# A change to a kernel

A Trainium2 kernel in raw Bass. Each change is traced through the code before it is run; then its result is given, and at the end why.

## The inputs

From the reference program:

~~~python
kernel_name = 'mk_adaln_d1_jaxref_r8_eb1c79'
~~~

The reference program's inputs, by name, type and shape:

~~~text
L0_attn_hidden_states: float32 [2, 512, 512]
L0_attn_Wq: float32 [4096, 512]
L0_attn_bq: float32 [4096]
L0_attn_Wk: float32 [1024, 512]
L0_attn_bk: float32 [1024]
L0_attn_Wv: float32 [1024, 512]
L0_attn_bv: float32 [1024]
L0_attn_Wo: float32 [512, 4096]
L0_attn_M: float32 [8, 128, 128]
L0_attn_z: float32 [8, 128]
L0_ffn_base_W: float32 [512, 512]
L0_ffn_base_b: float32 [512]
L0_ffn_router_W: float32 [15, 512]
L0_ffn_router_b: float32 [15]
L0_ffn_A: float32 [8, 16, 512]
L0_ffn_B: float32 [8, 512, 16]
L0_ffn_expert_map: int32 [15]
L0_c: float32 [2, 512]
L0_wmod: float32 [512, 3072]
~~~

## The kernel

This version passes the check below. Parts that the changes do not touch are left out, as marked.

~~~python
from contextlib import ExitStack
import concourse.bass as bass
from concourse import mybir
F32 = mybir.dt.float32
F32R = mybir.dt.float32r
I32 = mybir.dt.int32
ALU = mybir.AluOpType
ACT = mybir.ActivationFunctionType
AX = mybir.AxisListType
P = 128
B, S, HID = 2, 512, 512
HEADS, D = 8, 128
G = 4
KC = HID // P
TILES = B * S // P
TPB = TILES // B
UNITS = B * HEADS
E, R = 8, 16
NR = 2 * E - 1
ER = E * R
FW = HID + ER + NR + 1
FH = FW // 2
FB = HID - FH
EPS_DEN = 1e-6
EPS_LN = 1e-5
GATE_MIN = 0.25
SCALING = 2.0
RING = 3
SLOT = G * HID
# ... lines 30 to 37 stand in the diff
            return ctx.enter_context(nc.sbuf_tensor(name, shape, dt))
        def sem(name):
            return ctx.enter_context(nc.semaphore(name))
        x_sb = sb("x_sb", [P, TILES, HID])
        hn = sb("hn", [P, 2, HID])
        hfull = sb("hfull", [P, 2, HID])
        HT = sb("HT", [P, B, 2, KC, S], F32R)
        WQ = sb("WQ", [P, 2, HEADS, KC, D], F32R)
        sig, ql = [], []
# ... lines 47 to 53 left out
        MW = [MW_hi, nc.alloc_sbuf_tensor_at("MW_lo", [P, HEADS, HID], F32R, offset=at)]
        ring = sb("ring", [P, RING, SLOT])
        mT = sb("mT", [P, HEADS, D])
        lb_hi = sb("lb_hi", [P, HID], F32R)
        ident = sb("ident", [P, P])
        zcol = sb("zcol", [P, HEADS, 32])
        rfull = sb("rfull", [P, S])
# ... lines 61 to 66 stand in the diff
        pick_b = sb("pick_b", [P, 2], F32R)
        msk = sb("msk", [P, 8])
        sct = sb("sct", [P, KC, 32])
        cin = sb("cin", [P, KC, B])
# ... lines 71 to 73 left out
        mods = sb("mods", [P, 4, KC, B])
        stat = sb("stat", [P, TILES, 2, 6])
        mv = sb("mv", [P, 2, TILES, 2])
        rs = sb("rs", [P, 2, 6, TILES])
        mapi = sb("mapi", [P, NR], I32)
        mapf = sb("mapf", [P, NR])
        oneh = sb("oneh", [P, E, NR])
# ... lines 81 to 86 stand in the diff
        WQf = WQ[:, :, :, :, :].rearrange("p l h k d -> p (l h k d)")
        qhi = [HTf[:, 0, :].rearrange("p (h s) -> p h s", h=HEADS),
               WQf[:, 0:HEADS * S].rearrange("p (h s) -> p h s", h=HEADS)]
        h2 = HTf[:, 1, 0:2 * 2 * HID].rearrange("p (a l k t) -> p a l k t", a=2, l=2, k=KC)
# ... lines 91 to 99 left out
        bank = [ctx.enter_context(nc.psum_tensor(f"bank{i}", [P, 512], F32)) for i in range(8)]
        ps_main = [bank[0], bank[1]]
        ps_den = bank[2]
        ps_bc = [bank[3], bank[4]]
        ps_t = [bank[5], bank[6]]
        ps_h = bank[3:7]
# ... lines 106 to 116 stand in the diff
        bias_in = sem("bias_in")
        const = sem("const")
        ec_ready, silu_ready = sem("ec_ready"), sem("silu_ready")
        setup = sem("setup")
        mask_ready, zcol_ready, brow_ready = sem("mask_ready"), sem("zcol_ready"), sem("brow_ready")
        mod_done, mrow_ready, modT_done, mods_ready = sem("mod_done"), sem("mrow_ready"), sem("modT_done"), sem("mods_ready")
# ... lines 123 to 134 stand in the diff
        fwh_ready, fwl_ready, lbh_ready, lbl_ready = sem("fwh_ready"), sem("fwl_ready"), sem("lbh_ready"), sem("lbl_ready")
        o_done, og_ready, x2_ready = sem("o_done"), sem("og_ready"), sem("x2_ready")
        fr_done, f_done, rmax_ready, rexp_ready, route, hw_ready = sem("fr_done"), sem("f_done"), sem("rmax_ready"), sem("rexp_ready"), sem("route"), sem("hw_ready")
        hwT_done, hwh_ready, hwl_ready, l_done = sem("hwT_done"), sem("hwh_ready"), sem("hwl_ready"), sem("l_done")
# ... lines 139 to 141 left out
        def slot(name):
            return item[name] % RING
# ... lines 144 to 146 left out
        def _(sp):
# ... lines 148 to 159 left out
            def load(name):
# ... lines 161 to 165 left out
                if name.startswith("mod"):
                    src = wmod_d[MODS[i][1]]
                elif name.startswith("wq"):
                    src = wq_d[i]
                elif name.startswith("wo"):
                    src = wo_d[i]
                elif name.startswith("fw"):
                    dst = dst[:, 0:2 * FW].rearrange("p (k n) -> p k n", k=2)[:, :, 0:FW - 1]
                    src = fw_d[:, 2 * i:2 * i + 2, :]
# ... lines 175 to 181 stand in the diff
            for t in range(TPB):
# ... lines 183 to 193 stand in the diff
            for name in ITEMS[4:]:
                load(name)
            for t in range(TILES):
                sp.wait_ge(res_ready, t + 1)
# ... lines 198 to 200 left out
        def _(pool):
# ... lines 202 to 220 left out
            def wq_lo(h):
                pool.wait_ge(wqh_ready, h + 1)
                src = ring[:, slot(f"wq{h // 4}"), :].rearrange("p (h n) -> p h n", h=4)[:, h % 4, :]
                hi, lo = (WQ[:, l, h, :, :].rearrange("p k d -> p (k d)") for l in range(2))
                pool.tensor_tensor(lo, src, hi.bitcast(F32), ALU.subtract).then_inc(wql_pool, 1)
            def q_split(n):
                b, h = divmod(n, HEADS)
                if h == 1:
                    pool.wait_ge(q_done, HEADS * (b + 1))
                pool.wait_ge(qn_ready, n + 1)
                pool.tensor_scalar(qhi[b][:, h, :], sig[b][:, h, :], 1.0, 1.0, ALU.mult, ALU.mult).then_inc(qh_pool, 1)
# ... lines 232 to 237 stand in the diff
                pool.tensor_tensor(w[:, 0:2 * HID], w[:, 0:2 * HID], w[:, 2 * HID:4 * HID], ALU.add).then_inc(woa_ready, 1)
                pool.wait_ge(woa_ready, h + 1)
                pool.tensor_tensor(wosum[:, h, :], w[:, 0:HID], w[:, HID:2 * HID], ALU.add).then_inc(wos_ready, 1)
# ... lines 241 to 252 left out
            for i in range(2):
                landed(pool, f"fw{i}")
                src = ring[:, slot(f"fw{i}"), 0:2 * FW].rearrange("p (k n) -> p k n", k=2)[:, :, 0:FW - 1]
                pool.tensor_scalar(fhi[:, 2 * i:2 * i + 2, 0:FW - 1], src, 1.0, 1.0, ALU.mult, ALU.mult).then_inc(fwh_ready, 1)
            landed(pool, "lb")
            pool.tensor_scalar(lbs[0], ring[:, slot("lb"), 0:HID], 1.0, 1.0, ALU.mult, ALU.mult).then_inc(lbh_ready, 1)
            for k in range(KC):
                pool.wait_ge(fwh_ready, k // 2 + 1)
                raw = ring[:, slot(f"fw{k // 2}"), 0:2 * FW].rearrange("p (k n) -> p k n", k=2)[:, k % 2, 0:FW - 1]
                pool.tensor_tensor(flo(k)[:, 0:FW - 1], raw, fhi[:, k, 0:FW - 1].bitcast(F32),
                                   ALU.subtract).then_inc(fwl_ready, 1)
# ... lines 264 to 269 stand in the diff
            act.wait_ge(c_in, 16)
            act.activation(ce[:, 0, :, :], cin[:, :, :], ACT.Exp, scale=-1.0).then_inc(ec_ready, 1)
            def mod_evac(i):
# ... lines 273 to 278 left out
            def modulate(n, layer, b, k, dst, src):
                return act.activation(dst, src, ACT.Identity, bias=mods[:, 2 * layer, k, b:b + 1],
                                      scale=mods[:, 2 * layer + 1, k, b:b + 1])
            def ln1_chunk(n):
# ... lines 283 to 295 stand in the diff
                act.wait_ge(t_done, n + 1)
                act.wait_ge(mods_ready, 4)
                act.wait_ge(lo_ready, n - 1)
                if t >= 2:
                    act.wait_ge(f_done, t - 1)
# ... lines 301 to 307 stand in the diff
                act.wait_ge(q_done, u + 1)
                if u == 0:
                    act.wait_ge(bq_ready, 1)
# ... lines 311 to 315 left out
                act.activation(et[:, u % 2, :], et[:, u % 2, :], ACT.Exp, scale=-1.0).then_inc(e_ready, 1)
            def q_hi(n):
                b, h = divmod(n, HEADS)
                if h == 0:
# ... lines 320 to 361 stand in the diff
            def step(ins):
                steps[0] += 1
                ins.then_inc(setup, 1)
                dve.wait_ge(setup, steps[0])
# ... lines 366 to 370 left out
            def stats(n, layer, t):
                dve.bn_stats(stat[:, t, layer, :], x_sb[:, t, :]).then_inc(st_ready, 1)
                dve.wait_ge(st_ready, 2 * n + 1)
                dve.bn_aggr(mv[:, layer, t, :], stat[:, t, layer, :]).then_inc(st_ready, 1)
            def rsqrt(n, layer, lo, hi):
                v, hv, y, t = (rs[:, layer, i, lo:hi] for i in (0, 1, 2, 3))
                step(dve.tensor_scalar(v, mv[:, layer, lo:hi, 1], EPS_LN, None, ALU.add))
                step(dve.tensor_scalar(hv, v, -0.5, None, ALU.mult))
                step(dve.tensor_scalar(t.bitcast(I32), v.bitcast(I32), 1, None, ALU.logical_shift_right))
                step(dve.tensor_scalar(y.bitcast(I32), t.bitcast(I32), -1.0, float(0x5F3759DF), ALU.mult, ALU.add))
                for i in range(3):
                    if hi - lo == 1:
                        step(dve.scalar_tensor_tensor(out=t, in0=y, scalar=hv, in1=y, op0=ALU.mult, op1=ALU.mult))
                    else:
                        step(dve.tensor_tensor(t, y, y, ALU.mult))
                        step(dve.tensor_tensor(t, t, hv, ALU.mult))
                    ins = dve.scalar_tensor_tensor(out=y, in0=t, scalar=1.5, in1=y, op0=ALU.add, op1=ALU.mult)
                    if i < 2:
                        step(ins)
                ins.then_inc(newton, 1)
                dve.wait_ge(newton, n + 1)
            def apply(n, layer, t):
                if n >= TPB:
                    dve.wait_ge(t_done, n - 1)
                dve.tensor_scalar(ln_tile(n), x_sb[:, t, :], mv[:, layer, t, 0:1], rs[:, layer, 2, t:t + 1],
                                  ALU.subtract, ALU.mult).then_inc(hn_ready, 1)
# ... lines 397 to 408 stand in the diff
                src = ring[:, slot(f"wq{h // 4}"), :].rearrange("p (h n) -> p h n", h=4)[:, h % 4, :]
                hi, lo = (WQ[:, l, h, :, :].rearrange("p k d -> p (k d)") for l in range(2))
                dve.tensor_tensor(lo, src, hi.bitcast(F32), ALU.subtract).then_inc(wql_ready, 1)
            def mod_finish(i, n):
                dve.wait_ge(modT_done, n + 1)
                src = mod_bank([0, 1, 4, 5][i]).rearrange("p (k q r) -> p k r q", k=KC, q=4)[:, :, 0:B, :]
                dst = mods[:, i, :, :]
# ... lines 416 to 420 left out
            def gate_finish(n):
                dve.wait_ge(gate_done, n + 1)
                src = gate_bank(n)
                g, b = divmod(n, 2)
                dst = gates[:, g, b, :]
                tmp = rfull[:, :]
                step(dve.tensor_scalar(dst, src[:, :], 0.0, 0.5, ALU.is_ge, ALU.subtract))
                step(dve.scalar_tensor_tensor(out=tmp, in0=src[:, :], scalar=4.0, in1=dst, op0=ALU.mult, op1=ALU.mult))
                dve.scalar_tensor_tensor(out=dst, in0=tmp, scalar=2.0 * GATE_MIN, in1=dst, op0=ALU.max,
                                         op1=ALU.mult).then_inc(gate_ready, 1)
            def sig_q(u):
                b, h = divmod(u, HEADS)
# ... lines 433 to 453 stand in the diff
                dve.tensor_tensor(ql[b][:, h, :], sig[b][:, h, :], qhi[b][:, h, :].bitcast(F32), ALU.subtract).then_inc(ql_ready, 1)
            def mw_lo(h):
                dve.wait_ge(mwh_ready, h + 1)
                dve.tensor_tensor(MW[1][:, h, :], ps_t[h % 2][:, :], MW[0][:, h, :].bitcast(F32), ALU.subtract).then_inc(mwl_ready, 1)
# ... lines 458 to 466 left out
            for a in range(2):
                step(dve.tensor_tensor(pick[:, 4 * a:4 * a + 4], idq[:, :, a], idq[:, :, a + 2], ALU.add))
            step(dve.tensor_reduce(msk[:, 2:3], idq[:, :, 2:4], AX.XY, ALU.add))
            step(dve.tensor_scalar(msk[:, 0:1], msk[:, 2:3], -1.0, None, ALU.mult))
            step(dve.tensor_scalar(msk[:, 1:2], ident[:, 32:33], -1.0, None, ALU.mult))
# ... lines 472 to 489 stand in the diff
            for u in range(UNITS):
                for h in FOLD_STEPS.get(u - 1, ()):
# ... lines 492 to 517 stand in the diff
                    dve.scalar_tensor_tensor(out=brow[:, :], in0=brow[:, :].bitcast(F32), scalar=msk[:, 1:2], in1=braw,
                                             op0=ALU.mult, op1=ALU.add).then_inc(brow_ready, 1)
                    dve.wait_ge(brow_ready, 1)
                if u == 2:
                    dve.wait_ge(z_in, 16)
                    dve.wait_ge(const, 4)
# ... lines 524 to 542 stand in the diff
                dve.tensor_tensor(et[:, 0, :], ps_main[t % 2][:, :], gates[:, 0, b, :], ALU.mult).then_inc(og_ready, 1)
                dve.wait_ge(og_ready, t + 1)
                dve.tensor_tensor(x_sb[:, t, :], et[:, 0, :], x_sb[:, t, :], ALU.add).then_inc(x2_ready, 1)
# ... lines 546 to 550 left out
            def route_weights(t):
# ... lines 552 to 554 left out
                step(dve.reciprocal(sms[:, t % 2, 0, 2:3], sms[:, t % 2, 0, 1:2]))
                step(dve.max(top8, ex))
                step(dve.match_replace(rest, top8, ex, 0.0))
                step(dve.tensor_tensor(top, ex, rest, ALU.subtract))
# ... lines 559 to 565 stand in the diff
                                  w8s.unsqueeze(2).broadcast_to([P, E, R]), ALU.mult).then_inc(hw_ready, 1)
            def hw_lo(t):
                dve.wait_ge(hwh_ready, t + 1)
                dve.tensor_tensor(hwT[:, 1, :], ps_mod[:, 0:P], hwT[:, 0, :].bitcast(F32), ALU.subtract).then_inc(hwl_ready, 1)
            def ffn_out(t):
                b = t // TPB
                dve.wait_ge(l_done, t + 1)
                dve.tensor_tensor(et[:, 1, 0:FH], ps_ffn[t % 2][0][:, 0:FH], gates[:, 1, b, 0:FH], ALU.mult).then_inc(fg_ready, 1)
                dve.tensor_tensor(et[:, 1, FH:HID], ps_ffn[t % 2][1][:, 0:FB], gates[:, 1, b, FH:HID], ALU.mult).then_inc(fg_ready, 1)
# ... lines 575 to 580 stand in the diff
                if s < TILES:
# ... lines 582 to 607 stand in the diff
                landed(pe, f"mod{i}")
                if i == 0:
                    pe.wait_ge(silu_ready, 1)
# ... lines 611 to 617 stand in the diff
                                    skip_group_check=True)
                ins.then_inc(mod_done, 1)
            def mod_transpose(i):
                pe.wait_ge(mrow_ready, i + 1)
                for k in range(KC):
                    ins = pe.transpose(mod_bank(i)[:, k * P:(k + 1) * P], mod_row(i)[:, k * P:(k + 1) * P], ident[:, :])
                ins.then_inc(modT_done, 1)
            def gate_rows(n, i):
                pe.wait_ge(mrow_ready, i + 1)
# ... lines 627 to 640 stand in the diff
                    ins = pe.transpose(ps_h[k][:, (t % TPB) * P:(t % TPB + 1) * P], ln_tile(t)[:, k * P:(k + 1) * P],
                                       ident[:, :])
                ins.then_inc(t_done, 1)
            def ln2_transpose(t):
                pe.wait_ge(hn_ready, TILES + t + 1)
# ... lines 646 to 697 stand in the diff
                          stop=True).then_inc(mw_done, 1)
            def project(t, heads):
                b, tt = divmod(t, TPB)
# ... lines 701 to 711 stand in the diff
                        lhs = (qhi if a == 0 else ql)[b][:, h, cols]
                        ins = pe.matmul(ps_main[t % 2][:, :], lhs, MW[w][:, h, :],
                                        start=(h == 0 and a == 0 and w == 0), stop=(h == HEADS - 1 and a == 1))
                if heads[-1] == HEADS - 1:
                    ins.then_inc(o_done, 1)
            def ffn(t):
                pe.wait_ge(lo_ready, TILES + t + 1)
# ... lines 719 to 724 stand in the diff
                    pe.wait_ge(fg_ready, 2 * (t - 1))
                if t == 0:
                    pe.wait_ge(brow_ready, 1)
                for half in (1, 0):
                    dst = ps_ffn[t % 2][half][:, 0:FH]
                    cols = slice(half * FH, (half + 1) * FH)
                    pe.matmul(dst, pick_b[:, 0:1].broadcast_to([P, P]), brow[:, cols], start=True, stop=False)
                    for k in range(KC):
                        pe.matmul(dst, h2[:, t % 2, 0, k, :], fhi[:, k, cols], start=False, stop=False)
                        pe.matmul(dst, h2[:, t % 2, 0, k, :], flo(k)[:, cols], start=False, stop=False)
                        ins = pe.matmul(dst, h2[:, t % 2, 1, k, :], fhi[:, k, cols], start=False, stop=(k == KC - 1))
                    ins.then_inc(fr_done if half else f_done, 1)
            def hw_transpose(t):
                pe.wait_ge(hw_ready, t + 1)
                if t == 0:
                    pe.wait_ge(mods_ready, 4)
                else:
                    pe.wait_ge(hwl_ready, t)
                pe.transpose(ps_mod[:, 0:P], hw, ident[:, :]).then_inc(hwT_done, 1)
            def lora(t):
                pe.wait_ge(hwl_ready, t + 1)
                if t == 0:
                    pe.wait_ge(lbl_ready, 1)
                for dst, cols in ((ps_ffn[t % 2][0][:, 0:FH], slice(0, FH)), (ps_ffn[t % 2][1][:, 0:FB], slice(FH, HID))):
                    for a, w in ((0, 0), (0, 1), (1, 0)):
# ... lines 750 to 770 stand in the diff
                for h in FOLD_STEPS.get(u, ()):
                    fold(h)
                if 10 <= u < 14:
                    spread(2 * (u - 10))
                    spread(2 * (u - 10) + 1)
                if u in (9, 11):
# ... lines 777 to 802 stand in the diff
    import numpy as np
    import concourse.bacc as bacc
# ... lines 805 to 836 left out
~~~

## The check

Each version is built for the chip and then run in the instruction-level simulator with its race detector on. The run must end, and the outputs must be finite and agree with the reference within bounds. A version can fail by a data race, a semaphore race, a deadlock, NaN or inf, wrong values, a read of memory that it has not written, or a refusal by the build. The simulator fills memory that was never written with NaN and refuses most reads of bytes that still belong to an earlier tile.

## Change 1, to the kernel above

~~~diff
--- before.py
+++ after.py
@@ -30,8 +30,8 @@
 MODS = [("sa", 0), ("ca", 1), ("ga", 2), ("gb", 5), ("sb", 3), ("cb", 4)]
 MOD_STEPS = {2: 2, 5: 3, 9: 4, 11: 5}
 FOLD_STEPS = {8: (0, 1), 9: (2,), 10: (3,), 11: (4,), 12: (5,), 13: (6,), 14: (7,)}
-ITEMS = ["mod0", "mod1", "wq0", "wq1", "mod2", "mod3", "wo0", "wo1", "wo2", "wo3", "mod4", "wo4", "wo5", "mod5",
-         "wo6", "wo7", "fw0", "fw1", "lb"]
+ITEMS = ["mod0", "mod1", "wq0", "wq1", "mod2", "wo0", "mod3", "wo1", "wo2", "wo3", "wo4", "mod4", "wo5", "wo6",
+         "mod5", "wo7", "fw0", "fw1", "lb"]
 def build(nc, x_d, c_d, wmod_d, wq_d, bq_d, z_d, wo_d, m_d, fw_d, lb_d, bb_d, rb_d, map_d, out_d):
     with ExitStack() as ctx:
         def sb(name, shape, dt=F32):
@@ -61,6 +61,7 @@
         rrow = sb("rrow", [P, S], F32R)
         gates = sb("gates", [P, 2, B, HID])
         mrow = sb("mrow", [P, HID])
+        rden_hi = sb("rden_hi", [P, TPB, 4, 2], F32R)
         et = sb("et", [P, 2, S])
         brow = sb("brow", [P, FW], F32R)
         pick = sb("pick", [P, HEADS], F32R)
@@ -81,6 +82,8 @@
         sm = sb("sm", [P, 2, 4, 16])
         sms = sb("sms", [P, 2, 4, 8])
         wt = sb("wt", [P, E, NR])
+        rden = wt[:, :, :].rearrange("p e r -> p (e r)")[:, 0:TPB * HEADS] \
+            .rearrange("p (c j a) -> p c j a", c=TPB, j=4)
         hw = rfull[:, 0:ER]
         hwT = rrow[:, 0:2 * P].rearrange("p (l t) -> p l t", l=2)
         HTf = HT[:, :, :, :, :].rearrange("p b l k s -> p b (l k s)")
@@ -106,11 +109,13 @@
         ps_mod = bank[7]
         ps_ffn = [[bank[5], bank[6]], [bank[3], bank[4]]]
         def mod_bank(i):
-            return (ps_den if i == 1 else ps_mod)[:, :]
+            return (ps_den if i in (1, 3) else ps_mod)[:, :]
         def mod_row(i):
             return (rfull if i == 1 else mrow)[:, :]
         def gate_bank(n):
-            return ps_mod if n % 2 else ps_den
+            return ps_mod if n in (1, 2) else ps_den
+        def bc_bank(n):
+            return (ps_t if n in (10, 11) else ps_bc)[n % 2]
         x_in = [sem(f"x_in{t}") for t in range(TILES)]
         ring_in = [sem(f"ring_in{s}") for s in range(RING)]
         c_in, z_in, bq_in, m_in, map_in = sem("c_in"), sem("z_in"), sem("bq_in"), sem("m_in"), sem("map_in")
@@ -123,12 +128,13 @@
         gate_done, gate_ready = sem("gate_done"), sem("gate_ready")
         gate_tmp = sem("gate_tmp")
         st_ready, newton = sem("st_ready"), sem("newton")
-        full_first = sem("full_first")
+        full_dve = sem("full_dve")
         hn_ready, t_done, full_ready, hi_ready, lo_ready = sem("hn_ready"), sem("t_done"), sem("full_ready"), sem("hi_ready"), sem("lo_ready")
         wq_first = sem("wq_first")
         wqh_ready, wql_ready, wql_pool = sem("wqh_ready"), sem("wql_ready"), sem("wql_pool")
         q_done, neg_ready, e_ready, bq_ready, sig_ready = sem("q_done"), sem("neg_ready"), sem("e_ready"), sem("bq_ready"), sem("sig_ready")
-        den_done, r_ready, rrow_ready = sem("den_done"), sem("r_ready"), sem("rrow_ready")
+        den_done, den_sb, denT_done = sem("den_done"), sem("den_sb"), sem("denT_done")
+        rfull_zero, r_ready, rT_done, rrow_ready = sem("rfull_zero"), sem("r_ready"), sem("rT_done"), sem("rrow_ready")
         bc_done, qn_ready, qh_act, qh_pool = sem("bc_done"), sem("qn_ready"), sem("qh_act"), sem("qh_pool")
         ql_ready, ql_pool = sem("ql_ready"), sem("ql_pool")
         woa_ready, wos_ready, mw_done, mwh_ready, mwl_ready = sem("woa_ready"), sem("wos_ready"), sem("mw_done"), sem("mwh_ready"), sem("mwl_ready")
@@ -175,7 +181,6 @@
                 else:
                     dst, src = dst[:, 0:HID], lb_d
                 if name == "wq0":
-                    sp.dma_start(dst[:, 0:KC * D], src[:, 0:KC * D]).then_inc(wq_first, 16)
                     dst, src = dst[:, KC * D:SLOT], src[:, KC * D:SLOT]
                 sp.dma_start(dst, src).then_inc(ring_in[n % RING], 16)
             sp.dma_start(cin[:, :, :], c_d).then_inc(c_in, 16)
@@ -183,11 +188,12 @@
                 sp.dma_start(x_sb[:, t, :], x_d[t]).then_inc(x_in[t], 16)
             load("mod0")
             load("mod1")
+            sp.dma_start(ring[:, slot("wq0"), 0:KC * D], wq_d[0][:, 0:KC * D]).then_inc(wq_first, 16)
+            for t in range(TPB, TILES):
+                sp.dma_start(x_sb[:, t, :], x_d[t]).then_inc(x_in[t], 16)
             load("wq0")
             sp.dma_start(bqs[:, 0, :], bq_d).then_inc(bq_in, 16)
             sp.dma_start(zin[:, :], z_d).then_inc(z_in, 16)
-            for t in range(TPB, TILES):
-                sp.dma_start(x_sb[:, t, :], x_d[t]).then_inc(x_in[t], 16)
             load("wq1")
             sp.dma_start(mT[:, :, :], m_d).then_inc(m_in, 16)
             sp.dma_start(mapi[:, :], map_d.broadcast_to([P, NR])).then_inc(map_in, 16)
@@ -232,6 +238,11 @@
                 pool.wait_ge(qh_pool, n // 2 + 1)
                 pool.tensor_tensor(ql[b][:, h, :], sig[b][:, h, :], qhi[b][:, h, :].bitcast(F32),
                                    ALU.subtract).then_inc(ql_pool, 1)
+            def q_lo(n):
+                b, h = divmod(n, HEADS)
+                pool.wait_ge(qh_act, n // 2 + 1)
+                pool.tensor_tensor(ql[b][:, h, :], sig[b][:, h, :], qhi[b][:, h, :].bitcast(F32),
+                                   ALU.subtract).then_inc(ql_pool, 1)
             def wo_sum(h):
                 landed(pool, f"wo{h}")
                 w = ring[:, slot(f"wo{h}"), :]
@@ -264,6 +275,7 @@
             pool.wait_ge(lbh_ready, 1)
             pool.tensor_tensor(lbs[1], ring[:, slot("lb"), 0:HID], lbs[0].bitcast(F32), ALU.subtract).then_inc(lbl_ready, 1)
             for n in range(HEADS + 1, UNITS, 2):
+                q_lo(n - 1)
                 q_split(n)
         @block.scalar
         def _(act):
@@ -283,13 +295,11 @@
                 b, k = divmod(n, KC)
                 act.wait_ge(t_done, TPB * (b + 1))
                 act.wait_ge(mods_ready, 2)
-                if n == 0:
-                    modulate(n, 0, b, k, HT[:, b, 0, k, :], ps_h[k][:, :]).then_inc(hi_ready, 1)
+                act.wait_ge(lo_ready, n - 1)
+                modulate(n, 0, b, k, hfull[:, n % 2, :], ps_h[k][:, :]).then_inc(full_ready, 1)
+                if b == 0:
                     return
-                if n >= 2:
-                    act.wait_ge(lo_ready, n - 1)
-                modulate(n, 0, b, k, hfull[:, n % 2, :], ps_h[k][:, :]).then_inc(full_ready, 1)
-                act.wait_ge(full_ready, n)
+                act.wait_ge(full_ready, n - 1)
                 act.activation(HT[:, b, 0, k, :], hfull[:, n % 2, :], ACT.Copy).then_inc(hi_ready, 1)
             def ln2_tile(t):
                 n = TILES + t
@@ -301,7 +311,7 @@
                 for k in range(KC):
                     ins = modulate(n, 1, t // TPB, k, hfull[:, n % 2, k * P:(k + 1) * P], ps_den[:, k * P:(k + 1) * P])
                 ins.then_inc(full_ready, 1)
-                act.wait_ge(full_ready, n)
+                act.wait_ge(full_ready, n - 1)
                 act.activation(h2[:, t % 2, 0, :, :].rearrange("p k t -> p (k t)"), hfull[:, n % 2, :],
                                ACT.Copy).then_inc(hi_ready, 1)
             def exp_q(u):
@@ -320,42 +330,64 @@
                     act.wait_ge(q_done, HEADS * (b + 1))
                 act.wait_ge(qn_ready, n + 1)
                 act.activation(qhi[b][:, h, :], sig[b][:, h, :], ACT.Copy).then_inc(qh_act, 1)
+            def den_rows(b):
+                act.wait_ge(den_done, 2 * b + 2)
+                if b == 0:
+                    act.wait_ge(t_done, TILES)
+                act.activation(hn[:, 0, :], ps_den[:, :], ACT.Copy).then_inc(den_sb, 1)
+            def r_rows(b):
+                act.wait_ge(rT_done, b + 1)
+                if b == 1:
+                    act.wait_ge(bc_done, HEADS)
+                act.activation(rrow[:, :], ps_den[:, :], ACT.Copy).then_inc(rrow_ready, 1)
             def mw_hi(h):
                 act.wait_ge(mw_done, h + 1)
                 act.activation(MW[0][:, h, :], ps_t[h % 2][:, :], ACT.Copy).then_inc(mwh_ready, 1)
+            def hw_hi(t):
+                act.wait_ge(hwT_done, t + 1)
+                if t >= 1:
+                    act.wait_ge(l_done, t)
+                act.activation(hwT[:, 0, :], ps_mod[:, 0:P], ACT.Copy).then_inc(hwh_ready, 1)
+            def route_exp(t):
+                act.wait_ge(rmax_ready, t + 1)
+                act.activation(sm[:, t % 2, 0, 0:NR], ps_ffn[t % 2][1][:, FB + ER:FB + ER + NR], ACT.Exp,
+                               bias=sms[:, t % 2, 0, 0:1], accum_out=sms[:, t % 2, 0, 1:2]).then_inc(rexp_ready, 1)
             mod_evac(0)
             mod_evac(1)
-            for n in range(KC):
-                ln1_chunk(n)
+            act.wait_ge(t_done, TPB)
+            act.wait_ge(mods_ready, 2)
+            for k in range(KC):
+                modulate(k, 0, 0, k, HT[:, 0, 0, k, :], ps_h[k][:, :]).then_inc(hi_ready, 1)
+            ln1_chunk(2)
+            ln1_chunk(3)
             for u in range(UNITS):
+                if u == 9:
+                    den_rows(0)
                 if u in MOD_STEPS:
                     mod_evac(MOD_STEPS[u])
                 for h in FOLD_STEPS.get(u - 1, ()):
                     mw_hi(h)
+                if u == 10:
+                    r_rows(0)
                 exp_q(u)
-                if u == 5:
-                    ln1_chunk(KC)
-                if 5 <= u < 8:
-                    ln1_chunk(u)
+                if 3 <= u < 7:
+                    ln1_chunk(u + 1)
                 if 11 <= u < 15:
                     q_hi(2 * (u - 11))
             for s in range(TILES + 3):
-                if s in (1, 2, 3):
-                    q_hi(6 + 2 * s)
-                if s == 3:
-                    q_hi(14)
-                if 0 <= s - 3 < TILES:
-                    act.wait_ge(hwT_done, s - 2)
-                    if s - 3 >= 1:
-                        act.wait_ge(l_done, s - 3)
-                    act.activation(hwT[:, 0, :], ps_mod[:, 0:P], ACT.Copy).then_inc(hwh_ready, 1)
+                if s in (0, 1):
+                    (den_rows, r_rows)[s](1)
+                if s in (2, 3):
+                    q_hi(4 * s)
+                    q_hi(4 * s + 2)
+                if 0 <= s - 3 and s < TILES:
+                    hw_hi(s - 3)
                 if 0 <= s - 1 < TILES:
                     ln2_tile(s - 1)
                 if 0 <= s - 2 < TILES:
-                    t = s - 2
-                    act.wait_ge(rmax_ready, t + 1)
-                    act.activation(sm[:, t % 2, 0, 0:NR], ps_ffn[t % 2][1][:, FB + ER:FB + ER + NR], ACT.Exp,
-                                   bias=sms[:, t % 2, 0, 0:1], accum_out=sms[:, t % 2, 0, 1:2]).then_inc(rexp_ready, 1)
+                    route_exp(s - 2)
+                if s >= TILES:
+                    hw_hi(s - 3)
         @block.vector
         def _(dve):
             steps = [0]
@@ -397,12 +429,14 @@
             def split_lo(n, dst):
                 dve.wait_ge(hi_ready, n + 1)
                 dve.tensor_tensor(dst[1], hfull[:, n % 2, :], dst[0].bitcast(F32), ALU.subtract).then_inc(lo_ready, 1)
-            def ln1_full_first():
-                dve.wait_ge(hi_ready, 1)
-                dve.tensor_scalar(hfull[:, 0, :], ps_h[0][:, :], mods[:, 1, 0, 0:1], mods[:, 0, 0, 0:1],
-                                  ALU.mult, ALU.add).then_inc(full_first, 1)
-                dve.wait_ge(full_first, 1)
+            def ln1_full(k):
+                dve.wait_ge(hi_ready, k + 1)
+                dve.tensor_scalar(hfull[:, k, :], ps_h[k][:, :], mods[:, 1, k, 0:1], mods[:, 0, k, 0:1],
+                                  ALU.mult, ALU.add).then_inc(full_dve, 1)
+                dve.wait_ge(full_dve, k + 1)
             def ln1_lo(n):
+                if n in (2, 3):
+                    dve.wait_ge(full_ready, n - 1)
                 split_lo(n, [HT[:, n // KC, l, n % KC, :] for l in range(2)])
             def wq_lo(h):
                 dve.wait_ge(wqh_ready, h + 1)
@@ -433,21 +467,20 @@
                 dve.wait_ge(e_ready, u + 1)
                 dve.scalar_tensor_tensor(out=sig[b][:, h, :], in0=ps_main[u % 2][:, :], scalar=bqs[:, 1, h:h + 1],
                                          in1=et[:, u % 2, :], op0=ALU.add, op1=ALU.max).then_inc(sig_ready, 1)
-            def recip(b, half):
-                cols = slice(half * S // 2, (half + 1) * S // 2)
-                dve.wait_ge(den_done, 2 * b + 2)
-                step(dve.tensor_scalar(rfull[:, cols], ps_den[:, cols], EPS_DEN, None, ALU.add))
-                step(dve.reciprocal(rfull[:, cols], rfull[:, cols]))
-                if half == 1:
-                    if b == 1:
-                        dve.wait_ge(bc_done, HEADS)
-                    step(dve.tensor_scalar(rrow[:, :], rfull[:, :], 1.0, None, ALU.mult))
-                    dve.scalar_tensor_tensor(out=rrow[:, :], in0=rrow[:, :].bitcast(F32), scalar=msk[:, 0:1],
-                                             in1=rfull[:, :], op0=ALU.mult, op1=ALU.add).then_inc(rrow_ready, 1)
+            def recip(b):
+                dve.wait_ge(denT_done, b + 1)
+                r, hi = rden, rden_hi[:, :, :, :]
+                dst = rfull[:, :].rearrange("p (c j i) -> p c j i", c=TPB, j=4)
+                step(dve.tensor_scalar(r, ps_den[:, :].rearrange("p (c j i) -> p c j i", c=TPB, j=4)[:, :, :, 0:2],
+                                       EPS_DEN, None, ALU.add))
+                step(dve.reciprocal(r, r))
+                step(dve.tensor_scalar(hi, r, 1.0, None, ALU.mult))
+                dve.tensor_scalar(dst[:, :, :, 0:2], hi.bitcast(F32), 1.0, None, ALU.mult).then_inc(r_ready, 1)
+                dve.tensor_tensor(dst[:, :, :, 2:4], r, hi.bitcast(F32), ALU.subtract).then_inc(r_ready, 1)
             def q_norm(n):
                 b, h = divmod(n, HEADS)
                 dve.wait_ge(bc_done, n + 1)
-                dve.tensor_tensor(sig[b][:, h, :], sig[b][:, h, :], ps_bc[n % 2][:, :], ALU.mult).then_inc(qn_ready, 1)
+                dve.tensor_tensor(sig[b][:, h, :], sig[b][:, h, :], bc_bank(n)[:, :], ALU.mult).then_inc(qn_ready, 1)
             def q_lo(n):
                 b, h = divmod(n, HEADS)
                 dve.wait_ge(qh_act, n // 2 + 1)
@@ -472,18 +505,19 @@
             for b in range(B):
                 step(dve.tensor_reduce(msk[:, 4 + b:5 + b], idq[:, :, b], AX.X, ALU.add))
             dve.tensor_tensor(pick_b[:, 0:1], ident[:, 0:1], ident[:, 32:33], ALU.add).then_inc(mask_ready, 1)
+            for t in (4, 5):
+                dve.wait_ge(x_in[t], 16)
+                stats(t, 0, t)
             wq_lo(0)
             mod_finish(0, 0)
             mod_finish(1, 1)
             dve.wait_ge(mods_ready, 2)
-            ln1_full_first()
-            ln1_lo(0)
-            ln1_lo(1)
-            wq_lo(1)
+            for k in range(2):
+                ln1_full(k)
+                ln1_lo(k)
             ln1_lo(2)
             ln1_lo(3)
-            wq_lo(2)
-            wq_lo(3)
+            wq_lo(1)
             dve.wait_ge(bq_in, 16)
             step(dve.tensor_scalar(bqs[:, 1, :], bqs[:, 0, :], 1.0, None, ALU.add))
             dve.tensor_scalar(bqs[:, 2, :], bqs[:, 0, :], -1.0, None, ALU.mult).then_inc(bq_ready, 1)
@@ -492,26 +526,33 @@
                     mw_lo(h)
                 if u in (10, 12):
                     mod_finish(u // 2 - 3, u // 2 - 3)
-                if u in (9, 10):
-                    recip(0, u - 9)
-                if u in (0, 1):
-                    for t in (TPB + 2 * u, TPB + 2 * u + 1):
-                        dve.wait_ge(x_in[t], 16)
-                        stats(t, 0, t)
-                if u == 2:
-                    dve.wait_ge(st_ready, 2 * TILES)
-                    rsqrt(1, 0, TPB, TILES)
-                if u in (3, 4):
-                    apply(2 * u - 2, 0, 2 * u - 2)
-                    apply(2 * u - 1, 0, 2 * u - 1)
-                if u in (6, 7):
-                    gate_finish(u - 4)
+                if u in (1, 2):
+                    apply(2 * u + 2, 0, 2 * u + 2)
+                    apply(2 * u + 3, 0, 2 * u + 3)
+                if u == 6:
+                    gate_finish(2)
+                if u == 7:
+                    gate_finish(3)
+                if u == 8:
+                    dve.wait_ge(gate_ready, 2 * B)
+                    dve.memset(rfull[:, :], 0.0).then_inc(rfull_zero, 1)
+                    dve.wait_ge(rfull_zero, 1)
+                if u == 9:
+                    recip(0)
                 if 11 <= u < 15:
                     q_norm(2 * (u - 11))
                     q_norm(2 * (u - 11) + 1)
                 if 12 <= u:
                     q_lo(2 * (u - 12))
                 sig_q(u)
+                if u == 0:
+                    for t in (6, 7):
+                        dve.wait_ge(x_in[t], 16)
+                        stats(t, 0, t)
+                    dve.wait_ge(st_ready, 2 * TILES)
+                    rsqrt(1, 0, TPB, TILES)
+                if u in (0, 1):
+                    wq_lo(u + 2)
                 if u == 1:
                     dve.wait_ge(bias_in, 64)
                     step(dve.tensor_scalar(brow[:, :], braw, 1.0, None, ALU.mult))
@@ -524,19 +565,15 @@
                     for a in range(2):
                         dve.tensor_copy(zcol[:, 4 * a:4 * a + 4, a::2],
                                         zin[:, 4 * a:4 * a + 4].unsqueeze(2).broadcast_to([P, 4, 16])).then_inc(zcol_ready, 1)
+                if 3 <= u < 7:
+                    ln1_lo(u + 1)
                 if u in (3, 4):
                     gate_finish(u - 3)
-                if u == 5:
-                    ln1_lo(KC)
-                if 5 <= u < 8:
-                    ln1_lo(u)
                 if u == 8:
                     dve.wait_ge(map_in, 16)
                     step(dve.tensor_copy(mapf[:, :], mapi[:, :]))
                     for e in range(E):
                         step(dve.tensor_scalar(oneh[:, e, :], mapf[:, :], float(e), None, ALU.is_equal))
-            recip(1, 0)
-            recip(1, 1)
             def attn_out(t):
                 b = t // TPB
                 dve.wait_ge(o_done, t + 1)
@@ -559,7 +596,9 @@
                 step(dve.tensor_tensor(wt[:, :, :], oneh[:, :, :], top.unsqueeze(1).broadcast_to([P, E, NR]), ALU.mult))
                 step(dve.tensor_reduce(w8, wt[:, :, :], AX.X, ALU.add))
                 step(dve.tensor_scalar(w8s, w8, sms[:, t % 2, 0, 2:3], SCALING, ALU.mult, ALU.mult))
-                if t >= 1:
+                if t == 0:
+                    dve.wait_ge(rT_done, B)
+                else:
                     dve.wait_ge(hwT_done, t)
                 dve.tensor_tensor(hw.rearrange("p (e r) -> p e r", e=E),
                                   ps_ffn[t % 2][1][:, FB:FB + ER].rearrange("p (e r) -> p e r", e=E),
@@ -575,6 +614,8 @@
                 dve.wait_ge(fg_ready, 2 * t + 2)
                 dve.tensor_tensor(x_sb[:, t, :], et[:, 1, :], x_sb[:, t, :], ALU.add).then_inc(res_ready, 1)
             for s in range(TILES + 3):
+                if s == 0:
+                    recip(1)
                 if s == 3:
                     q_norm(14)
                     q_norm(15)
@@ -582,26 +623,29 @@
                     attn_out(s)
                     stats(TILES + s, 1, s)
                     dve.wait_ge(st_ready, 2 * (TILES + s + 1))
-                if 0 <= s - 3 < TILES:
+                if 0 <= s - 3 and s < TILES:
                     hw_lo(s - 3)
                 if s < TILES:
                     rsqrt(2 + s, 1, s, s + 1)
                     apply(TILES + s, 1, s)
-                if s < 3:
-                    q_norm(8 + 2 * s)
-                    q_norm(9 + 2 * s)
                 if 0 <= s - 1 < TILES:
                     split_lo(TILES + s - 1, [h2[:, (s - 1) % 2, l, :, :].rearrange("p k t -> p (k t)") for l in range(2)])
-                if s in (1, 2, 3):
-                    q_lo(6 + 2 * s)
-                if s == 3:
-                    q_lo(14)
+                for n in {1: (8, 9, 10, 11), 2: (12, 13)}.get(s, ()):
+                    q_norm(n)
                 if 0 <= s - 2 < TILES:
                     route_max(s - 2)
-                if 0 <= s - 3 < TILES:
+                if 0 <= s - 3 and s <= TILES:
+                    if s == TILES:
+                        hw_lo(s - 3)
                     ffn_out(s - 3)
+                if s == TILES + 1:
+                    hw_lo(s - 3)
                 if 0 <= s - 2 < TILES:
                     route_weights(s - 2)
+                if s > TILES:
+                    if s == TILES + 2:
+                        hw_lo(s - 3)
+                    ffn_out(s - 3)
         @block.tensor
         def _(pe):
             def mod_rows(i):
@@ -611,7 +655,7 @@
                 if i in (2, 5):
                     pe.wait_ge(mods_ready, {2: 1, 5: 3}[i])
                 if i in (3, 4):
-                    pe.wait_ge(gate_ready, {3: B, 4: 2 * B}[i])
+                    pe.wait_ge(gate_ready, {3: 1, 4: 3}[i])
                 w = ring[:, slot(f"mod{i}"), :].rearrange("p (k n) -> p k n", k=KC)
                 for k in range(KC):
                     ins = pe.matmul(mod_bank(i)[32 * k:32 * k + 32, :], sct[:, k, :], w[:, k, :], start=True, stop=True,
@@ -627,14 +671,16 @@
                 if n == 0:
                     pe.wait_ge(mask_ready, 1)
                     pe.wait_ge(mods_ready, 2)
+                if n == 2:
+                    pe.wait_ge(gate_ready, 2)
                 b = n % 2
                 pe.matmul(gate_bank(n)[:, :], msk[:, 4 + b:5 + b].broadcast_to([P, P]), mrow[:, :], start=True,
                           stop=True).then_inc(gate_done, 1)
             def ln1_transpose(t):
                 pe.wait_ge(hn_ready, t + 1)
                 if t >= TPB:
-                    pe.wait_ge(full_first, 1)
-                    pe.wait_ge(full_ready, KC - 1)
+                    pe.wait_ge(full_dve, 2)
+                    pe.wait_ge(full_ready, KC - 2)
                 if t == 0:
                     pe.wait_ge(const, 3)
                 for k in range(KC):
@@ -646,52 +692,62 @@
                 if t == 0:
                     pe.wait_ge(rrow_ready, 2)
                 else:
-                    pe.wait_ge(full_ready, TILES + t - 1)
+                    pe.wait_ge(full_ready, TILES + t - 2)
                 for k in range(KC):
                     ins = pe.transpose(ps_den[:, k * P:(k + 1) * P], ln_tile(TILES + t)[:, k * P:(k + 1) * P], ident[:, :])
                 ins.then_inc(t_done, 1)
-            def query(u):
+            def query(u, half):
                 b, h = divmod(u, HEADS)
-                if u < HEADS // 2:
-                    pe.wait_ge(wql_ready, h + 1)
-                elif u < HEADS:
-                    pe.wait_ge(wql_pool, h - HEADS // 2 + 1)
-                if u >= 2:
-                    pe.wait_ge(sig_ready, u - 1)
-                n = 0
+                if half == 0:
+                    if u < HEADS // 2:
+                        pe.wait_ge(wql_ready, h + 1)
+                    elif u < HEADS:
+                        pe.wait_ge(wql_pool, h - HEADS // 2 + 1)
+                    if u >= 2:
+                        pe.wait_ge(sig_ready, u - 1)
                 for k in range(KC):
                     if h == 0:
-                        pe.wait_ge(lo_ready, KC * b + k + 1)
-                    for w, a in ((0, 0), (0, 1), (1, 0)):
-                        ins = pe.matmul(ps_main[u % 2][:, :], WQ[:, w, h, k, :], HT[:, b, a, k, :],
-                                        start=(n == 0), stop=(n == 3 * KC - 1))
-                        n += 1
-                ins.then_inc(q_done, 1)
+                        pe.wait_ge(lo_ready if half else hi_ready, KC * b + k + 1)
+                    for w in range(1 if half else 2):
+                        ins = pe.matmul(ps_main[u % 2][:, :], WQ[:, w, h, k, :], HT[:, b, half, k, :],
+                                        start=(half == 0 and k == 0 and w == 0), stop=(half == 1 and k == KC - 1))
+                if half == 1:
+                    ins.then_inc(q_done, 1)
             def den(b, a):
                 pe.wait_ge(sig_ready, HEADS * b + 4 * a + 4)
                 if a == 0:
                     if b == 0:
                         pe.wait_ge(zcol_ready, 2)
-                        pe.wait_ge(gate_ready, 3)
+                        pe.wait_ge(gate_ready, 4)
                     else:
                         pe.wait_ge(rrow_ready, 1)
                 for j in range(4):
                     ins = pe.matmul(ps_den[32 * j:32 * j + 32, :], zcol[:, 4 * a + j, :], sig[b][:, 4 * a + j, :],
                                     start=(a == 0), stop=(a == 1), skip_group_check=True)
                 ins.then_inc(den_done, 1)
+            def den_transpose(b):
+                pe.wait_ge(den_sb, b + 1)
+                for c in range(TPB):
+                    ins = pe.transpose(ps_den[:, c * P:(c + 1) * P], hn[:, 0, c * P:(c + 1) * P], ident[:, :])
+                ins.then_inc(denT_done, 1)
+            def r_transpose(b):
+                pe.wait_ge(r_ready, 2 * b + 2)
+                for c in range(TPB):
+                    ins = pe.transpose(ps_den[:, c * P:(c + 1) * P], rfull[:, c * P:(c + 1) * P], ident[:, :])
+                ins.then_inc(rT_done, 1)
             def spread(n):
                 b, h = divmod(n, HEADS)
                 if h == 0:
                     pe.wait_ge(rrow_ready, b + 1)
-                if n >= 2:
-                    pe.wait_ge(qn_ready, n - 1)
-                pe.matmul(ps_bc[n % 2][:, :], pick[:, h:h + 1].broadcast_to([P, P]), rrow[:, :], start=True,
+                if n >= 2 and n not in (10, 11):
+                    pe.wait_ge(qn_ready, n - 3 if n in (12, 13) else n - 1)
+                pe.matmul(bc_bank(n)[:, :], pick[:, h:h + 1].broadcast_to([P, P]), rrow[:, :], start=True,
                           stop=True).then_inc(bc_done, 1)
             def fold(h):
                 pe.wait_ge(wos_ready, h + 1)
                 if h == 0:
                     pe.wait_ge(m_in, 16)
-                    pe.wait_ge(full_ready, TILES - 1)
+                    pe.wait_ge(full_ready, TILES - 2)
                 if h >= 2:
                     pe.wait_ge(mwl_ready, h - 1)
                 pe.matmul(ps_t[h % 2][:, :], mT[:, h, :], wosum[:, h, :], start=True,
@@ -701,11 +757,14 @@
                 if heads[0] == 0:
                     if t == 0:
                         pe.wait_ge(mwl_ready, HEADS)
+                        pe.wait_ge(sig_ready, UNITS - 1)
+                    if t == 1:
                         pe.wait_ge(sig_ready, UNITS)
                     if t >= 2:
                         pe.wait_ge(og_ready, t - 1)
-                    pe.wait_ge(ql_ready, HEADS // 2 * (b + 1))
-                    pe.wait_ge(ql_pool, HEADS // 2 * (b + 1))
+                    if b == 0:
+                        pe.wait_ge(ql_ready, HEADS // 2)
+                    pe.wait_ge(ql_pool, HEADS // 2 + HEADS * b)
                 cols = slice(tt * P, (tt + 1) * P)
                 for h in heads:
                     for a, w in ((0, 0), (0, 1), (1, 0)):
@@ -719,6 +778,7 @@
                 if t == 0:
                     pe.wait_ge(fwl_ready, KC)
                     pe.wait_ge(const, 8)
+                    pe.wait_ge(qn_ready, 12)
                 if t == 1:
                     pe.wait_ge(qn_ready, UNITS)
                 if t >= 2:
@@ -750,21 +810,28 @@
                         ins = pe.matmul(dst, hwT[:, a, :], lbs[w][:, cols], start=False, stop=True, skip_group_check=True)
                 ins.then_inc(l_done, 1)
             mod_rows(0)
-            for t in range(TPB):
-                ln1_transpose(t)
+            ln1_transpose(0)
+            ln1_transpose(1)
             mod_rows(1)
             mod_transpose(0)
+            ln1_transpose(2)
+            ln1_transpose(3)
             mod_transpose(1)
             for u in range(UNITS):
-                query(u)
+                query(u, 0)
+                if u == 9:
+                    den_transpose(0)
+                if u == 10:
+                    r_transpose(0)
+                query(u, 1)
                 if u in (2, 5):
                     gate_rows(u // 3 * 2, u // 3 + 2)
                     gate_rows(u // 3 * 2 + 1, u // 3 + 2)
                 if u + 1 in MOD_STEPS:
                     mod_rows(MOD_STEPS[u + 1])
-                if u in (3, 4):
-                    ln1_transpose(2 * u - 2)
-                    ln1_transpose(2 * u - 1)
+                if u in (1, 2):
+                    ln1_transpose(2 * u + 2)
+                    ln1_transpose(2 * u + 3)
                 if u == 8:
                     den(0, 0)
                     den(0, 1)
@@ -777,26 +844,30 @@
                     mod_transpose(u // 2)
                 if u == 13:
                     den(1, 0)
-            den(1, 1)
             first, last = range(0, HEADS // 2), range(HEADS // 2, HEADS)
             for s in range(TILES + 3):
                 if s < TILES:
                     project(s, first)
+                    if s == 0:
+                        den(1, 1)
+                    if s == 1:
+                        r_transpose(1)
                     if s == 3:
                         spread(14)
                         spread(15)
                     project(s, last)
-                    if s < 3:
-                        spread(8 + 2 * s)
-                        spread(9 + 2 * s)
-                if s == TILES:
-                    ffn(s - 2)
+                    if s == 0:
+                        den_transpose(1)
+                    for n in {1: (8, 9, 10, 11), 2: (12, 13)}.get(s, ()):
+                        spread(n)
                 if 0 <= s - 1 < TILES:
                     ln2_transpose(s - 1)
-                if 0 <= s - 3 < TILES:
+                if 0 <= s - 3 and s < TILES:
                     hw_transpose(s - 3)
-                if 0 <= s - 2 < TILES and s != TILES:
+                if 0 <= s - 2 < TILES:
                     ffn(s - 2)
+                if s >= TILES:
+                    hw_transpose(s - 3)
                 if 0 <= s - 3 < TILES:
                     lora(s - 3)
 def kernel(**inputs):
~~~

### Trace

1. Hunks in order.
- ITEMS is reordered from item 5 on.
- `rden_hi` (128 bytes per partition) is added, and `rden` is laid over the first 32 of `wt`'s 120 floats.
- `mod_bank(3)` becomes ps_den, `gate_bank` is permuted, and `bc_bank` gives 10 and 11 to ps_t.
- Semaphores change: `full_dve`, `den_sb`, `denT_done`, `rfull_zero`, `rT_done`.
- SP moves x tiles 4..7 earlier. Pool gains `q_lo`.
- ACT: ln1 chunks, full_ready counts, `den_rows`, `r_rows`, tail order.
- DVE: `ln1_full`, a transposed `recip`, moved stats/apply, tail order.
- PE: mod/gate waits, split `query`, the two new transposes, spread/project/ffn waits, tail order.

2. Ring. Slots become wq1:0, mod2:1, wo0:2, mod3:0, wo1:1, wo2:2, wo3:0, wo4:1, mod4:2, wo5:0, wo6:1, mod5:2, wo7:0, fw0:1, fw1:2, lb:0. `slot(name)` follows. Could PE stall for ever at `mod_rows(5)` after query 10? mod5 is issued after wo6, whose slot needs wo4 consumed by Pool's `wo_sum(4)`. That sum needs only its own load. The release code in `load` and Pool's middle order are left out, so this closes only as far as printed. The wq_first piece goes to the unused slot 2, and wq0's remainder to disjoint columns.

3. full_ready. Chunks 0 and 1 do not count on it. Chunks 2 and 3 give 1 and 2, chunks 4..7 give 3..6, and LN2 n=8 gives 7. So `wait_ge(full_ready, n - 1)` is exact everywhere. `ln1_transpose(4)` waits full_dve 2 and full_ready 2, so all four ps_h banks are drained. fold(0) waits 6, which is chunk 7. `ln2_transpose(1)` waits 7, which is tile 8's read of ps_den.

4. hfull. DVE writes hfull[k] for k=0,1 after `hi_ready, k + 1`, so ACT has left bank k. ACT's chunk 2 writes hfull[0] after lo_ready 1, chunk 3 hfull[1] after lo_ready 2. `ln1_lo(2)` waits full_ready 1, chunk 2's own full write. No circular wait appears: lo 0 and 1 need only the four direct hi writes. In `ln1_full`, scale is mods[1] and bias mods[0], as in `modulate`.

5. Early LN. DVE takes stats 4,5 in setup, 6,7 at u=0, so st_ready's 2n+1 stays sequential. apply(4),(5) at u=1 wait t_done 3 and 4. PE transposes them after query 1. apply(6) waits t_done 5, met there, and tiles 6,7 are transposed after query 2. ACT chunk 4 at u=3 waits t_done 8. wq_lo(2),(3) at u=0,1 precede queries 2 and 3 without needing them.

6. query split. Half 0 issues (w0,a0),(w1,a0), half 1 (w0,a1): the same three products. Start falls only on half 0, k=0, w=0, and stop on half 1, k=3. Do the transposes inside an open group disturb it? They write ps_den, while the group is in ps_main. The Trainium skill's PSUM page says first_mm clears its own bank, so the bits survive. For u=0 and u=8 hi_ready and lo_ready are awaited per k with the right totals.

7. Mod and gate banks. mod2 uses bank 7. Gate 0 writes ps_den after mods_ready 2, gate 1 bank 7 after mrow_ready 3. mod3 writes ps_den after gate_ready 1, so gate 0 has been read. Gate 2 writes bank 7 after gate_ready 2. Gate 3 writes ps_den after mrow_ready 4. mod4 writes bank 7 after gate_ready 3. den(0,0) waits gate_ready 4. Each reader is covered.

8. Reciprocal path, b=0. den_done 2 follows query 8. ACT den_rows(0) waits t_done 8 and copies ps_den to hn[0]. PE overwrites ps_den after den_sb 1. Column 128c+32j+i holds head j for i=0 and head 4+j for i=1. DVE takes i=0:2, adds, inverts, splits, and writes hi to i 0:2 and lo to 2:4 of rfull, each dependent step awaited. Are the other 28 columns written? `dve.memset(rfull[:, :], 0.0)` at u=8 follows gate_ready 4 and no later writer disturbs them before recip(1). After r_transpose, rows 32j+a and 32j+a+2 hold hi and lo, matching `pick`. The operands have three free dims and one PSUM input, which is legal.

9. Does that path deadlock? DVE u=9 waits denT_done 1 inside query 9. PE there needs den_sb 1, from the start of ACT u=9, which needs only den_done 2 and t_done 8. PE query 10 needs sig 9 and r_ready 2, both from DVE u≤9. ACT r_rows(0) at u=10 gets rT_done 1 between the halves; spread(0) follows. mods_ready 3 for mod5 comes from DVE u=10 after modT_done 3 of u=9. No cycle.

10. b=1. den(1,0) waits rrow_ready 1; nothing touches ps_den until den(1,1) inside project(0). den_rows(1) writes hn[0]; den_transpose(1) reads it. Can apply(8) overwrite hn first? `recip(1)` leads DVE s=0 and waits denT_done 2, so no. r_rows(1) waits bc_done 8 before rewriting rrow. ln2_transpose(0) waits rrow_ready 2. `hw` over rfull waits rT_done 2. rden under wt is last read before r_ready 4, which orders r_transpose(1) and later o_done ahead of the first wt write.

11. Spread banks. 10 and 11 write banks 5 and 6 with no qn wait, but project(0) already awaited mwl_ready 8, so ps_t is drained. spread(12) waits qn 9 (index 8, bank 3), spread(13) waits 10 (index 9, bank 4), and 14,15 wait 13,14. ffn(0) on banks 5/6 waits qn_ready 12, ffn(1) on 3/4 waits 16. hwT over rrow is written after hwT_done 1, behind spread 15 on PE.

12. q splits. Pool's ql_pool counts 4 for b=0 and 8 for b=1: 12 in all, as `HEADS // 2 + HEADS * b` asks. Pool q_lo(8..14) waits qh_act 5..8, from ACT s=2 and 3. DVE supplies ql_ready 4 at u=12..15. project(0) waits sig 15 for bank 0 and project(1) waits 16 for bank 1.

13. Main loop s=3. ACT q_hi(14) needs q_norm(14), which opens DVE s=3 and needs spread(14) in project(3). hw_hi(0) needs hw_ready 1 from DVE s=2. DVE hw_lo(0) then runs, lora(0) and ffn_out(0) follow. No cycle.

14. Tail. s=8: PE ln2_transpose(7), ffn(6), hw_transpose(5), lora(5). ACT runs ln2_tile(7), route_exp(6), hw_hi(5); DVE split_lo, route_max(6), hw_lo(5), ffn_out(5), route_weights(6). At s=9 ffn(7) waits fg_ready 12, given by ffn_out(5). DVE runs route_max(7), hw_lo(6), route_weights(7), ffn_out(6). s=10: hw_lo(7), ffn_out(7). Each index runs once; route_weights(7) waits hwT_done 7, given at PE s=9.

15. Space grows by 128 bytes, and the total cannot be formed. `full_first` and the old `recip` calls are gone from every printed line.

16. Weighing: no printed line yields a race, cycle or wrong index. The riskiest new access is den_rows(1) reusing hn[0] beside apply(8), closed by `dve.wait_ge(denT_done, b + 1)` in recip(1). Remaining doubt lies in the omitted ring releases and aliases. The forecast is a pass.

Verdict before the run: it passes the check (chance of passing: 85 in 100).

### Result

The version passed the check.

## Why change 1 passed

A near version failed with a data race:

~~~text
RaceCondition: Single-core race (core 0)
WRITE(rfull) without proper synchronization with prior op READ(rfull) which is DVE instruction #103, but this WRITE is only synchronized with DVE instructions through #102.
Prior Instruction I-761 : DVE TensorScalarPtr wait:S[setup]>=44 out=[dt.float32@gates_set+1536:[[2048, 128], [1, 512]]] in=[dt.float32@rfull_set:[[512, 128], [1, 512]], 0.5, dt.float32@gates_set+1536:[[2048, 128], [1, 512]]] op0=AluOpType.max reverse0=False op1=AluOpType.mult reverse1=False apply_transpose=False is_tensor_scalar_addr=False is_scalar_tensor_tensor=True is_tensor_tensor_scan=False negate_second_output=False  update:S[gate_ready]++1
[cut]
~~~

From that version to this one:

~~~diff
--- before.py
+++ after.py
@@ -535,4 +535,5 @@
                     gate_finish(3)
                 if u == 8:
+                    dve.wait_ge(gate_ready, 2 * B)
                     dve.memset(rfull[:, :], 0.0).then_inc(rfull_zero, 1)
                     dve.wait_ge(rfull_zero, 1)
~~~

The easiest place to break is the new `dve.memset(rfull[:, :], 0.0)` at u=8. `gate_finish` uses `rfull` as `tmp`, and its last instruction reads `tmp` and increments only `gate_ready`. `gate_finish(3)` runs at u=7 on the same engine, and `sig_q(7)` adds no wait on that read. In this version `dve.wait_ge(gate_ready, 2 * B)` waits for 4, the increment of that fourth read.

The near version lacks exactly this line. Its message names the reader, I-761, which is DVE #103: it takes `rfull` as input, writes `gates` and increments `gate_ready`. The WRITE of `rfull` is synchronized only through #102. The message does not print the writer, but the memset is the first write of `rfull` after that read in the order of the DVE code, and the added wait stands directly before it.

The rule comes from the message: on DVE a write needs a wait or an explicit drain that covers an earlier instruction's read of the same bytes, though both are on one engine. Here `den(0, 0)` also waits `gate_ready` 4, but the signals behind that wait reach DVE only at u=9, after the memset. The kernel before the change had no memset; its first later write of `rfull`, in `recip(0, 0)`, followed `den_done`, and PE had waited `gate_ready` 4 in `mod_rows(4)`.

Harm on the chip was not run. The Trainium skill measures a stale read after a write, not this write after a read.

The trace in hindsight. The forecast was right. Step 8 decided it: it quoted the memset, placed it after `gate_ready` 4 and asked who writes the other columns. It did not spell out that the fourth increment belongs to the read of `tmp` in `gate_finish(3)`, and step 16 ranked `hn[0]` as the riskiest access instead. The ring release in step 2 rested on left-out lines of `load` and Pool; the simulator's pass settles that doubt and the question of aliases for the checker only.

To carry over. When a change adds a clear of a buffer that an earlier helper borrows as scratch, find the scratch's last reader and check that a wait that covers that reader's completion, or an explicit drain, precedes the clear, also on the same engine.
